# A change to a kernel

A Trainium2 kernel in raw Bass. Each change is traced through the code before it is run; then its result is given, and at the end why.

## The inputs

The reference program's inputs, by name, type and shape:

~~~text
x: float32 [128, 32, 256]
ctx_1024: float32 [128, 257, 256]
L0_xattn_Wq: float32 [256, 256]
L0_xattn_bq: float32 [256]
L0_xattn_Wk: float32 [256, 256]
L0_xattn_bk: float32 [256]
L0_xattn_Wv: float32 [256, 256]
L0_xattn_bv: float32 [256]
L0_xattn_Wo: float32 [256, 256]
L0_xattn_bo: float32 [256]
L0_attn_q_w: float32 [256, 256]
L0_attn_q_b: float32 [256]
L0_attn_k_w: float32 [256, 256]
L0_attn_k_b: float32 [256]
L0_attn_v_w: float32 [256, 256]
L0_attn_v_b: float32 [256]
L0_attn_o_w: float32 [256, 256]
L0_attn_o_b: float32 [256]
L0_attn_qn_scale: float32 [256]
L0_attn_kn_scale: float32 [256]
L0_ffn_gate_w: float32 [256, 8]
L0_ffn_gate_b: float32 [8]
L0_ffn_w1: float32 [8, 256, 1024]
L0_ffn_b1: float32 [8, 1024]
L0_ffn_w2: float32 [8, 1024, 256]
L0_ffn_b2: float32 [8, 256]
~~~

## The kernel

This version passes the check below. Parts that the changes do not touch are left out, as marked.

~~~python
from contextlib import ExitStack
import numpy as np
import concourse.bass as bass
from concourse import mybir
F32 = mybir.dt.float32
F32R = mybir.dt.float32r
BF16 = mybir.dt.bfloat16
I32 = mybir.dt.int32
ALU = mybir.AluOpType
ACT = mybir.ActivationFunctionType
AX = mybir.AxisListType
P = 128
B, L, D = 128, 32, 256
S = 257
SM = 256
H, HD = 16, 16
C = D // P
TB = P // L
T = B * L // P
HH = H // C
MT = H * L // P
E, CAP, F = 8, 160, 1024
FT = F // P
CR = CAP - P
ROW = 2 * D + 2
SCALE = 1.0 / np.sqrt(HD)
# ... lines 27 to 33 left out
def constants():
# ... lines 35 to 51 left out
    put("token", (E * CAP + p)[:, None])
    put("mhalf", -0.5)
    put("sentinel", 0.0)
# ... lines 55 to 60 stand in the diff
def floor0(count):
    return max(count, 0)
def build(nc, a, out):
    ctx = ExitStack()
    with ctx:
        def sb(name, shape, dt=F32):
            return ctx.enter_context(nc.sbuf_tensor(name, shape, dt))
# ... lines 68 to 72 left out
        wq, wk, wv, wo, av, ao = (sb(n, [P, C, D]) for n in ("wq", "wk", "wv", "wo", "av", "ao"))
        aqk = sb("aqk", [P, C, 2 * D])
        gw = sb("gw", [P, C, E])
        const = sb("const", [P, NCONST])
        wk_p, wv_p, av_p = (sb(n, [P, 2, C, D], F32R) for n in ("wk_p", "wv_p", "av_p"))
        b_qz = sb("b_qz", [P, C, 2])
        aqk_p = sb("aqk_p", [P, 2, C, 2 * D], F32R)
# ... lines 80 to 84 left out
        r_qk = sb("r_qk", [P, 2 * D])
        r_g = sb("r_g", [P, E])
        ctxT = sb("ctxT", [P, 2, C, 2, S])
# ... lines 88 to 97 left out
        att = sb("att", [P, C, P])
        xr, x1, x1b, y1, sq = (sb(n, [P, D]) for n in ("xr", "x1", "x1b", "y1", "sq"))
        y1T_p = sb("y1T_p", [P, 2, C, P], F32R)
        qk, qkc, qks = sb("qk", [P, 2 * D]), sb("qkc", [P, 2 * D]), sb("qks", [P, 2 * D])
        qkT = sb("qkT", [P, 2 * C, P])
        qbd2 = sb("qbd2", [P, C, HH, P])
        v2a = sb("v2a", [P, H, HD + 1])
        th, tabs, sneg = (sb(n, [P, 2 * D]) for n in ("th", "tabs", "sneg"))
        ssum, rsum2 = sb("ssum", [P, H]), sb("rsum2", [P, H])
        att2n, att2 = sb("att2n", [P, D]), sb("att2", [P, C, P])
        row = sb("row", [P, ROW])
        y2T = sb("y2T", [P, C, P])
# ... lines 110 to 113 left out
        msq, mse, rrms = sb("msq", [P, 1]), sb("mse", [P, 1]), sb("rrms", [P, 1])
        logit, lm, nlm, ex, se = (sb(n, [P, w]) for n, w in (("logit", E), ("lm", 1), ("nlm", 1), ("ex", E), ("se", 1)))
        eqr, top, oh = sb("eqr", [P, E]), sb("top", [P, 1]), sb("oh", [P, E], BF16)
# ... lines 117 to 124 stand in the diff
        ffb = sb("ffb", [P, E * (FT + C)])
        b1 = ffb[:, 0:E * FT].rearrange("p (e t) -> p e t", e=E)
        b2 = ffb[:, E * FT:E * (FT + C)].rearrange("p (e c) -> p e c", e=E)
# ... lines 128 to 134 left out
        score = ps("score", [P, MT, 512])
        kps, vps = ps("kps", [P, 2 * SM]), ps("vps", [P, C, D])
        shared = ps("shared", [P, 512])
        gather = ps("gather", [P, C, 2, P])
        sh_c = shared[:, 0:C * P].rearrange("p (c n) -> p c n", c=C)
        spare = score[:, 1, 0:C * P]
# ... lines 141 to 147 stand in the diff
            pt_done pta_evac ptb_evac pv_done ext_step
            xrb_done o1_ps x1_step x1_done x1_pow y1_done sq_done rms_step rrms_done x1b_done y1t_ps
# ... lines 150 to 156 stand in the diff
            settled""".split()
        s = {n: sem(n) for n in names}
        ctx_in = [sem("ctx_in0"), sem("ctx_in1")]
        block = ctx.enter_context(nc.Block())
        def settle(eng):
            eng.sem_inc(s["settled"], 1)
        def load_paired(eng, dst, src, done):
            for n in range(C):
                for e in range(C):
# ... lines 166 to 175 stand in the diff
            return k["sin"].rearrange("p (d o) -> p d o", o=2)[:, :, o].unsqueeze(1).to_broadcast([P, 2 * H, HD // 2])
        def once(t, n=0):
            return t == n
        def norms_ahead(i):
            return i <= T - 3
        @block.sync
        def _(sp):
            def load_ctx(t, r):
                sp.wait_ge(s["ctx_parts"], floor0(TB * (t - 1) + 2 * r + 2))
# ... lines 185 to 218 left out
            def body(i, half):
# ... lines 220 to 239 left out
                if s1:
                    if once(i, 1):
                        sp.wait_ge(s["zeroed"], 1)
                    sp.wait_ge(s["qkT_done"], i)
                    send_diag(lambda h: qkT[HD * h:HD * (h + 1), 0:C, :],
                              lambda h: qbd2[HD * h:HD * (h + 1), :, h, :], "qbd2_in")
                if i <= T - 3:
                    load_ctx(i + 2, 1)
# ... lines 248 to 256 stand in the diff
                sp.dma_start(b_[:, r, :], slots[bass.ds(CAP * e + P, CR), columns]).then_inc(s[f"{done}{r}"], 16)
            for r in range(2):
# ... lines 259 to 279 left out
        def _(pe):
            mm = nc.tensor.matmul
# ... lines 282 to 291 left out
                    last = nc.tensor.transpose(sh_c[:, c], xn[:, c * P:(c + 1) * P], k["ident"])
# ... lines 293 to 342 left out
            def transpose_probs(t, j, c):
                pe.wait_ge(s["norm_done"], 2 * (TB * t + j) + c + 1)
                for g in range(2):
                    for n in range(2):
                        at = n * HH * L + g * P
# ... lines 348 to 350 left out
            def weighted_values(t, j):
                b = TB * t + j
                pe.wait_ge(s["v_evac"], b + 1)
                if j == 0:
                    pe.wait_ge(s["ext_step"], floor0(2 * t))
                for c in range(C):
                    pe.wait_ge(s["ptb_evac" if c else "pta_evac"], b + 1)
                    for g in range(4):
                        for n in range(2):
                            last = mm(gather[32 * g:32 * g + 32, c, :, j * L:(j + 1) * L],
                                      vv[:, b_slot(j), n, c * P + 32 * g:c * P + 32 * g + 32],
# ... lines 362 to 371 stand in the diff
                for c in range(C):
                    last = nc.tensor.transpose(to[:, c], x[:, c * P:(c + 1) * P], k["ident"])
                last.then_inc(s[done], 1)
            def project_qk(t):
# ... lines 376 to 383 left out
            def project_v2(t, lo, hi):
                pe.wait_ge(s["y1T_parts"], t + 1)
                steps = [(c, x, y) for c in range(C) for x, y in PASSES]
                for c, x, y in steps[lo:hi]:
                    last = mm(spare, y1T_p[:, x, c, :], av_p[:, y, c, :],
                              start=(c, x) == (0, LO), stop=(c, y) == (C - 1, LO))
                if hi == 6:
                    last.then_inc(s["v2_ps"], 1)
            def transpose_qk(t):
                pe.wait_ge(s["rope_done"], t + 1)
# ... lines 394 to 409 stand in the diff
                        pe.wait_ge(s["zeroed"], 2)
# ... lines 411 to 424 stand in the diff
                pe.wait_ge(s["seen_done"], t + 1)
# ... lines 426 to 435 stand in the diff
            turn("xnT_done", 1)
            transpose_queries(0)
# ... lines 438 to 445 left out
            def body(i, half):
                q, xa, s1, s2 = stages(i)
                t1, t2 = i - 1, i - 2
                t3 = (t2 - 1) if i >= 3 else None
                between = {
                    (0, 1): s2 and (lambda: (turn("relu_done", t2 + 1), scores2(t2))),
# ... lines 452 to 458 stand in the diff
                                     s1 and (spare_free(xa, i, 1), transpose_rows(y1, "y1_done", t1, "y1t_ps", spare_c)),
                                     t3 is not None and (spare_free(xa, i, 1, 1), positions(t3))),
                    (1, 4): s2 and (lambda: self_values(t2, range(11, H))),
# ... lines 462 to 468 stand in the diff
                    (3, 3): s1 and (lambda: (spare_free(xa, i, 3), project_v2(t1, 0, 2))),
                    (3, 4): lambda: (s1 and project_v2(t1, 2, 6), s2 and (turn("logit_done", t2 + 1), gate(t2))),
# ... lines 471 to 474 left out
                for j in range(TB):
# ... lines 476 to 491 left out
                    short(j, 4)
                    if xa:
# ... lines 494 to 505 stand in the diff
            turn("dt_evac", 0)
            def transpose_dispatched(i, r):
# ... lines 508 to 511 left out
                    nc.tensor.transpose(dps[:, c, 0:P], y_a[:, r, c * P:(c + 1) * P], k["ident"])
# ... lines 513 to 521 left out
                    nc.tensor.transpose(kps[:, c * P:(c + 1) * P], eo[:, c, 0:P], k["ident"])
                    last = nc.tensor.transpose(vps[0:CR, 0, c * P:(c + 1) * P], eo[:, c, P:CAP], k["ident"])
# ... lines 524 to 559 left out
        def _(act):
# ... lines 561 to 569 left out
            def copy_rows(dst, src, ready, t, done):
                act.wait_ge(s[ready], t + 1)
                af(dst, src, ACT.Copy).then_inc(s[done], 1)
# ... lines 573 to 592 left out
            def keys(t, r, c):
# ... lines 594 to 596 left out
                af(kT[:, r, c, :, 0:SM], kps[:, :].rearrange("p (j s) -> p j s", j=2), ACT.Identity, bias=b_k[:, c:c + 1],
                   scale=1.0).then_inc(s["k_evac"], 1)
# ... lines 599 to 610 left out
            def probsT(t, j):
                b = TB * t + j
                if j == 2:
                    act.wait_ge(s["pt_done"], 2 * b + 1)
                    af(probT[:, 0, :, :].rearrange("p n x -> p (n x)"), score[:, 0, :], ACT.Copy).then_inc(s["pta_evac"], 1)
                act.wait_ge(s["pt_done"], 2 * b + 2)
                af(probT[:, 1, :, :].rearrange("p n x -> p (n x)"), score[:, 2, :], ACT.Copy).then_inc(s["ptb_evac"], 1)
            def rows_hi(t):
                act.wait_ge(s["y1t_ps"], t + 1)
                act.wait_ge(s["v2_ps"], t)
                af(y1T_p[:, HI], spare_c, ACT.Copy).then_inc(s["y1T_hi"], 1)
            def squares(t):
# ... lines 623 to 633 stand in the diff
            def sigmoid_exp(t):
                act.wait_ge(s["relu_done"], t + 1)
                af(sneg[:, :], sneg[:, :], ACT.Exp, scale=float(-SCALE)).then_inc(s["sneg_exp"], 1)
            def gate_exp(t):
                act.wait_ge(s["logit_done"], t + 1)
                act.wait_ge(s["route_step"], floor0(4 * t))
                af(ex[:, :], logit[:, :], ACT.Exp, bias=nlm[:, 0:1], scale=1.0, accum_out=se[:, 0:1]).then_inc(s["ex_done"], 1)
# ... lines 641 to 658 left out
            def body(i, half):
                q, xa, s1, s2 = stages(i)
                t1, t2 = i - 1, i - 2
                for j in range(TB):
# ... lines 663 to 697 left out
                    if j == 0 and s2:
                        sigmoid_abs(t2)
                    if xa:
# ... lines 701 to 712 stand in the diff
                for f in range(FT):
                    if f % 3 == 0:
                        act.wait_ge(s["h_ps"], 3 * e + f // 3 + 1)
                    af(hid[:, f, :], hps[f // 3][:, f % 3, :], ACT.Gelu_apprx_tanh,
                       bias=b1[:, bass.ds(e, 1), f:f + 1].rearrange("p a b -> p (a b)"), scale=1.0).then_inc(s["hid_done"], 1)
# ... lines 718 to 721 left out
        def _(dve):
# ... lines 723 to 739 left out
            def norm_x(t):
                dve.wait_ge(s["xq_in"], 16 * (t + 1))
                norm_stats(xq[:, :], "q", "xn_stat", 3 * t)
                dve.wait_ge(s["xn_pow"], t)
                v.tensor_scalar(ve["q"][:, :], mv["q"][:, 1:2], 1e-5, None, ALU.add).then_inc(s["xn_stat"], 1)
# ... lines 745 to 778 left out
                v.tensor_copy(probT[:, 0, :, :].rearrange("p n x -> p (n x)"), score[:, 0, :]).then_inc(s["pta_evac"], 1)
# ... lines 780 to 789 left out
                v.scalar_tensor_tensor(att[:, :, :], gather[:, :, 1, :], k["odd"], att[:, :, :], ALU.mult, ALU.add
                                       ).then_inc(s["ext_step"], 1)
# ... lines 792 to 796 left out
            def residual1(t):
                dve.wait_ge(s["o1_ps"], t + 1)
                dve.wait_ge(s["xrb_done"], t + 1)
                dve.wait_ge(s["x1b_done"], t)
                v.tensor_tensor(x1[:, :], shared[:, 0:D], xr[:, :], ALU.add).then_inc(s["x1_step"], 1)
            def residual1_stats(t):
                dve.wait_ge(s["x1_step"], 3 * t + 1)
                v.bn_stats(stat["1"][:, :], x1[:, :]).then_inc(s["x1_step"], 1)
            def residual1_mean(t):
                dve.wait_ge(s["x1_step"], 3 * t + 2)
                settle(dve)
                v.bn_aggr(mv["1"][:, :], stat["1"][:, :]).then_inc(s["x1_step"], 1)
                dve.wait_ge(s["x1_step"], 3 * t + 3)
                v.tensor_scalar(ve["1"][:, :], mv["1"][:, 1:2], 1e-5, None, ALU.add).then_inc(s["x1_done"], 1)
            def norm1(t):
                dve.wait_ge(s["x1_pow"], t + 1)
                v.tensor_scalar(y1[:, :], x1[:, :], mv["1"][:, 0:1], rstd["1"][:, 0:1], ALU.subtract, ALU.mult
                                ).then_inc(s["y1_done"], 1)
            def rows_lo(t):
                dve.wait_ge(s["y1T_hi"], t + 1)
                v.tensor_tensor(y1T_p[:, LO], spare_c, y1T_p[:, HI].bitcast(F32), ALU.subtract).then_inc(s["y1T_parts"], 1)
# ... lines 818 to 829 left out
            def rope_add(t):
                dve.wait_ge(s["qkc_done"], t + 1)
                dve.wait_ge(s["qks_done"], t + 1)
                v.tensor_tensor(qk[:, :], qkc[:, :], qks[:, :], ALU.add).then_inc(s["rope_done"], 1)
            def evac_v2(t):
                dve.wait_ge(s["v2_ps"], t + 1)
                v.tensor_tensor(v2a[:, :, 0:HD], spare.rearrange("p (h d) -> p h d", d=HD),
                                r_v2[:, :].rearrange("p (h d) -> p h d", d=HD), ALU.add).then_inc(s["v2_done"], 1)
            def sigmoid_product(t):
# ... lines 839 to 862 stand in the diff
                dve.wait_ge(s["x2_step"], 3 * t + 2)
                settle(dve)
# ... lines 865 to 878 stand in the diff
            def choose(t):
                dve.wait_ge(s["route_step"], 4 * t + 2)
# ... lines 881 to 891 stand in the diff
                dve.wait_ge(s["cum_ps"], t + 1)
                dve.wait_ge(s["oh_done"], t + 1)
                v.tensor_tensor(cumoh[:, :], counts, oh[:, :], ALU.mult).then_inc(s["cum_read"], 1)
                v.tensor_tensor(seen[:, :], seen[:, :], oh[:, :], ALU.add).then_inc(s["seen_done"], 1)
                dve.wait_ge(s["cum_read"], t + 1)
                v.tensor_reduce(pos[:, :], cumoh[:, :], AX.X, ALU.add).then_inc(s["pos_done"], 1)
            v.memset(qbd2[:], 0.0).then_inc(s["zeroed"], 1)
# ... lines 899 to 925 left out
            def body(i, half):
# ... lines 927 to 994 left out
                if s2:
                    norm2(t2)
# ... lines 997 to 1014 stand in the diff
                dve.wait_ge(s["dt_ps"], e + 1)
                dve.wait_ge(s["h_ps"], floor0(3 * e))
# ... lines 1017 to 1045 left out
        def _(pool):
            g = nc.gpsimd
            def power(n, ready, count, t, done):
                pool.wait_ge(s[ready], count)
                g.tensor_tensor(rstd[n][:, :], ve[n][:, :], k["mhalf"], ALU.pow).then_inc(s[done], 1)
            def residual_bias(t):
                pool.wait_ge(s["xr_in"], 16 * (t + 1))
                g.tensor_tensor(xr[:, :], xr[:, :], r_o[:, :], ALU.add).then_inc(s["xrb_done"], 1)
            def rms(t):
                pool.wait_ge(s["sq_done"], t + 1)
                settle(pool)
                g.tensor_scalar(mse[:, :], msq[:, :], 1e-8, None, ALU.add).then_inc(s["rms_step"], 1)
                pool.wait_ge(s["rms_step"], t + 1)
                g.tensor_tensor(rrms[:, :], mse[:, :], k["mhalf"], ALU.pow).then_inc(s["rrms_done"], 1)
            def residual_bias2(t):
                pool.wait_ge(s["y1_done"], t + 1)
                pool.wait_ge(s["x2_step"], floor0(3 * (t - 1) + 1))
                g.tensor_tensor(x1b[:, :], x1[:, :], r_o2[:, :], ALU.add).then_inc(s["x1b_done"], 1)
# ... lines 1064 to 1092 stand in the diff
                pool.wait_ge(s["route_step"], 4 * (t + 1))
                settle(pool)
# ... lines 1095 to 1101 stand in the diff
                t1, t2 = i - 1, i - 2
                if once(i):
                    power("q", "xn_stat", 6, 1, "xn_pow")
# ... lines 1105 to 1111 left out
                if s2:
                    power("2", "x2_done", t2 + 1, t2, "x2_pow")
                if norms_ahead(i):
# ... lines 1115 to 1123 stand in the diff
                    settle(pool)
                    for rows, res in ((x_a, fa), (x_b, fb)):
                        g.indirect_dma_start(out=out, out_offset=bass.IndirectOffsetOnAxis(
# ... lines 1127 to 1129 left out
def kernel(x, ctx_1024, L0_xattn_Wq, L0_xattn_bq, L0_xattn_Wk, L0_xattn_bk, L0_xattn_Wv, L0_xattn_bv, L0_xattn_Wo,
# ... lines 1131 to 1135 left out
    ctxT = np.asarray(ctx_1024).transpose(2, 0, 1)
# ... lines 1137 to 1154 left out
~~~

## The check

Each version is built for the chip and then run in the instruction-level simulator with its race detector on. The run must end, and the outputs must be finite and agree with the reference within bounds. A version can fail by a data race, a semaphore race, a deadlock, NaN or inf, wrong values, a read of memory that it has not written, or a refusal by the build. The simulator fills memory that was never written with NaN and refuses most reads of bytes that still belong to an earlier tile.

## Change 1, to the kernel above

~~~diff
--- before.py
+++ after.py
@@ -55,6 +55,7 @@
     t[:, CONST["sentinel"][0]] = np.full(P, 1 << 20, np.int32).view(np.float32)
     return t
 PASSES = ((1, 0), (0, 0), (0, 1))
+HOLDS = (8, 3, 0, 5, 2, 4, 2, 3, 24)
 HI, LO = 0, 1
 def paired(x):
     return x.rearrange("p (m e x) -> p e m x", m=4, e=C)
@@ -117,8 +118,7 @@
         seen = sb("seen", [P, E], BF16)
         cumoh, pos = sb("cumoh", [P, E]), sb("pos", [P, 1])
         first, slot, off, kept, slotf = (sb(n, [P, 1]) for n in ("first", "slot", "off", "kept", "slotf"))
-        away, token = sb("away", [P, 1]), sb("token", [P, 1])
-        sloti = sb("sloti", [P, 1], I32)
+        sloti, sloti_a, sloti_z = (sb(n, [P, 1], I32) for n in ("sloti", "sloti_a", "sloti_z"))
         w1 = sb("w1", [P, 2, C, F])
         w2 = sb("w2", [P, 2, FT, D])
         ffb_rows = sb("ffb_rows", [E * (FT + C), P])
@@ -141,7 +141,14 @@
         spare2_c = score[:, 3, 0:C * P].rearrange("p (c n) -> p c n", c=C)
         spare_c = spare.rearrange("p (c n) -> p c n", c=C)
         counts = score[:, 3, C * P:C * P + E]
-        sh_heads = shared[:, 0:H * (HD + 1)].rearrange("p (h d) -> p h d", d=HD + 1)
+        sh_heads, k_heads, s_heads = (x[:, 0:H * (HD + 1)].rearrange("p (h d) -> p h d", d=HD + 1)
+                                      for x in (shared, kps, score[:, 2, :]))
+        A, Z = T - 2, T - 1
+        half_c = score[:, 2, 0:P]
+        last_c = vps[:, 0, :].rearrange("p (c n) -> p c n", c=C)
+        halves2 = shared[:, 0:D], score[:, 2, 0:D]
+        chunks = vps[:, 0, 0:P], spare[:, 0:P]
+        row_z = ctxT[:, 0, 0].rearrange("p j s -> p (j s)")
         names = """const_in wq_in wkv_in weights_in bf_consts scaled zeroed last_in nlast_done bk_done vlast_done last_ps
             xq_in bq_in xr_in xn_stat xn_pow xn_done qt_ps xnT_done q_ps qT_done bq_done
             k_done k_evac v_done v_evac s_done max_done exp_done rsum_done norm_done
@@ -150,7 +157,7 @@
             qk_ps qk_done qkc_done qks_done rope_done v2_ps v2_done qkt_ps qkT_done qbd2_in s2_ps sig_flat
             pv2_ps ssum_step att2n_done at2_ps att2_done o2_ps x2_step x2_done x2_pow y2_done x2_out
             y2t_ps y2T_done g_ps route_step logit_done ex_done oh_done cum_ps pos_step cum_read seen_done pos_done
-            slot_step slot_done sent slots_init slots_zero away_done top_done
+            slot_step slot_done sent slots_init slots_zero top_done qbd_act qbd_dve sloti_done
             th_done relu_done tabs_done sneg_exp
             y_in0 y_in1 x_in0 x_in1 w1_in0 w1_in1 w2_in0 w2_in1 ffb_in ffb_ps ffb_done wk_in wv_in dt_ps dt_evac h_ps hid_done eo_ps eo_done et_ps fin_done fin_out0 fin_out1
             wparts_hi wparts_done ctx_hi ctx_parts y1T_hi y1T_parts
@@ -166,10 +173,10 @@
                     eng.dma_start(dst[:, n, e * P:(e + 1) * P].rearrange("p (m x) -> p m x", m=4),
                                   paired(src[n * P:(n + 1) * P, :])[:, e]).then_inc(s[done], 16)
         def tiles(body):
-            for i in range(T + 2):
+            for i in range(T):
                 body(i, i % 2)
         def stages(i):
-            return i <= T - 2, i <= T - 1, 1 <= i <= T, 2 <= i
+            return i <= T - 2, i <= T - 1, 1 <= i, 2 <= i
         def pairs(x):
             return x[:, :].rearrange("p (h d o) -> p h d o", d=HD // 2, o=2)
         def sines(o):
@@ -248,9 +255,13 @@
                 if once(i, 2):
                     load_experts()
                 if s2:
-                    sp.wait_ge(s["x2_done"], i - 1)
-                    sp.dma_start(out[bass.ds(P * (i - 2), P), :], row[:, D:2 * D]).then_inc(s["x2_out"], 16)
+                    store_x2(i - 2, row)
+            def store_x2(t, src):
+                sp.wait_ge(s["x2_done"], t + 1)
+                sp.dma_start(out[bass.ds(P * t, P), :], src[:, D:2 * D]).then_inc(s["x2_out"], 16)
             tiles(body)
+            store_x2(A, row)
+            store_x2(Z, row_z)
             sp.wait_ge(s["sent"], 16 * T)
             def load_rows(e, r, a_, b_, columns, done):
                 sp.dma_start(a_[:, r, :], slots[bass.ds(CAP * e, P), columns]).then_inc(s[f"{done}{r}"], 16)
@@ -362,10 +373,10 @@
                                       probT[:, c, n, 2 * L * g:2 * L * (g + 1)].rearrange("p (h q) -> p h q", h=2),
                                       start=n == 0, stop=n == 1)
                 last.then_inc(s["pv_done"], 1)
-            def project_out(x, w, ready, count, t, done):
+            def project_out(x, w, ready, count, done, to=shared):
                 pe.wait_ge(s[ready], count)
                 for c in range(C):
-                    last = mm(shared[:, 0:D], x[:, c, :], w[:, c, :], start=c == 0, stop=c == C - 1)
+                    last = mm(to[:, 0:D], x[:, c, :], w[:, c, :], start=c == 0, stop=c == C - 1)
                 last.then_inc(s[done], 1)
             def transpose_rows(x, ready, t, done, to):
                 pe.wait_ge(s[ready], t + 1)
@@ -394,16 +405,16 @@
                 for c in range(2 * C):
                     last = nc.tensor.transpose(shared[:, c * P:(c + 1) * P], qk[:, c * P:(c + 1) * P], k["ident"])
                 last.then_inc(s["qkt_ps"], 1)
-            def scores2(t):
-                pe.wait_ge(s["qbd2_in"], 16 * HH * (t + 1))
+            def scores2(t, to=shared):
+                pe.wait_ge(s["qbd2_in"], 16 * HH * min(t + 1, Z))
                 for c in range(C):
                     for j in range(TB):
-                        last = mm(shared[32 * j:32 * j + 32, c * D:(c + 1) * D], qkT[:, C + c, 32 * j:32 * j + 32],
+                        last = mm(to[32 * j:32 * j + 32, c * D:(c + 1) * D], qkT[:, C + c, 32 * j:32 * j + 32],
                                   qbd2[:, c, :, 32 * j:32 * j + 32], start=True, stop=True)
                 last.then_inc(s["s2_ps"], 1)
-            def self_values(t, heads):
+            def self_values(t, heads, to=shared, bank="shared", ends=(H - 1,)):
                 if heads[0] == 0:
-                    turn("att2n_done", t + 1)
+                    turn("att2n_done", t + len(ends), bank)
                     pe.wait_ge(s["sig_flat"], t + 1)
                     pe.wait_ge(s["v2_done"], t + 1)
                     if once(t):
@@ -411,14 +422,14 @@
                 for h in heads:
                     for j in range(TB):
                         rows = slice(32 * j, 32 * j + 32)
-                        last = mm(shared[rows, h * (HD + 1):(h + 1) * (HD + 1)], th[rows, h * L:(h + 1) * L], v2a[rows, h, :],
+                        last = mm(to[rows, h * (HD + 1):(h + 1) * (HD + 1)], th[rows, h * L:(h + 1) * L], v2a[rows, h, :],
                                   start=True, stop=True)
-                if heads[-1] == H - 1:
+                if heads[-1] in ends:
                     last.then_inc(s["pv2_ps"], 1)
-            def gate(t):
+            def gate(t, to=shared):
                 pe.wait_ge(s["y2T_done"], t + 1)
                 for c in range(C):
-                    last = mm(shared[:, 0:E], y2T[:, c, :], gw[:, c, :], start=c == 0, stop=c == C - 1)
+                    last = mm(to[:, 0:E], y2T[:, c, :], gw[:, c, :], start=c == 0, stop=c == C - 1)
                 last.then_inc(s["g_ps"], 1)
             def positions(t):
                 pe.wait_ge(s["oh_done"], t + 1)
@@ -426,10 +437,10 @@
                 pe.wait_ge(s["bf_consts"], 2)
                 mm(counts, tri_bf[:, :], oh[:, :], start=True, stop=False)
                 mm(counts, ones_bf[:, :], seen[:, :], start=False, stop=True).then_inc(s["cum_ps"], 1)
-            reader = ["const_in", 16]
-            def turn(sem_name, count):
-                pe.wait_ge(s[reader[0]], reader[1])
-                reader[:] = sem_name, count
+            reader = {"shared": ("const_in", 16), "kps": ("k_evac", C * B // 2)}
+            def turn(sem_name, count, bank="shared"):
+                pe.wait_ge(s[reader[bank][0]], reader[bank][1])
+                reader[bank] = sem_name, count
             def spare_free(xa, t, j, c=0):
                 if xa:
                     pe.wait_ge(s["exp_done"], 2 * (TB * t + j) + c + 1)
@@ -452,7 +463,7 @@
                     (0, 2): once(i) and (lambda: (turn("vlast_done", C), last_rows())),
                     (0, 3): xa and (lambda: keys(i, 1, 1, 0, 1)),
                     (0, 4): s1 and (lambda: (turn("x1_step", 3 * t1 + 1),
-                                             project_out(att, wo, "ext_step", 2 * t1 + 2, t1, "o1_ps"))),
+                                             project_out(att, wo, "ext_step", 2 * t1 + 2, "o1_ps"))),
                     (1, 0): q and (lambda: (turn("xnT_done", i + 2), transpose_queries(i + 1))),
                     (1, 1): s2 and (lambda: self_values(t2, range(0, 6))),
                     (1, 2): lambda: (s2 and self_values(t2, range(6, 11)),
@@ -462,7 +473,7 @@
                     (2, 0): s1 and (lambda: (turn("qk_done", t1 + 1), project_qk(t1))),
                     (2, 1): s2 and (lambda: (spare_free(xa, i, 2), transpose_rows(att2n, "att2n_done", t2, "at2_ps", spare_c))),
                     (2, 4): s2 and (lambda: (turn("x2_step", 3 * t2 + 1),
-                                             project_out(att2, ao, "att2_done", t2 + 1, t2, "o2_ps"))),
+                                             project_out(att2, ao, "att2_done", t2 + 1, "o2_ps"))),
                     (3, 0): s1 and (lambda: (turn("qkT_done", t1 + 1), transpose_qk(t1))),
                     (3, 1): q and (lambda: (turn("qT_done", i + 2), project_queries(i + 1))),
                     (3, 2): s2 and (lambda: (spare_free(xa, i, 3, 1), transpose_rows(row, "y2_done", t2, "y2t_ps", spare2_c))),
@@ -494,12 +505,82 @@
                         weighted_values(i, j)
             def transpose_biases():
                 pe.wait_ge(s["ffb_in"], 32)
-                pe.wait_ge(s["k_evac"], C * B // 2)
+                pe.wait_ge(s["v_evac"], B)
                 n = E * (FT + C)
-                nc.tensor.transpose(kps[:, 0:n], ffb_rows[:, :], k["ident"][0:n, 0:n]).then_inc(s["ffb_ps"], 1)
+                nc.tensor.transpose(vps[:, 1, 0:n], ffb_rows[:, :], k["ident"][0:n, 0:n]).then_inc(s["ffb_ps"], 1)
+            def transpose_half(c0, to, count):
+                pe.wait_ge(s["rope_done"], count)
+                for c in range(C):
+                    last = nc.tensor.transpose(to[c], qk[:, (c0 + c) * P:(c0 + c + 1) * P], k["ident"])
+                last.then_inc(s["qkt_ps"], 1)
+            def transpose_chunk(x, c, ready, count, to, done):
+                pe.wait_ge(s[ready], count)
+                nc.tensor.transpose(to, x[:, c * P:(c + 1) * P], k["ident"]).then_inc(s[done], 1)
+            def hold(n):
+                for _ in range(n):
+                    mm(score[:, 0, :], wk_p[:, HI, 0, 0:P], aqk_p[:, HI, 0, :], start=True, stop=True)
+            def drain():
+                turn("relu_done", A + 1, "kps")
+                scores2(A, kps)
+                transpose_biases()
+                pe.wait_ge(s["pta_evac"], B)
+                pe.wait_ge(s["ptb_evac"], B)
+                turn("x1_step", 3 * Z + 1)
+                project_out(att, wo, "ext_step", 2 * Z + 2, "o1_ps")
+                hold(HOLDS[0])
+                pe.wait_ge(s["v2_done"], A + 1)
+                transpose_rows(y1, "y1_done", Z, "y1t_ps", spare_c)
+                self_values(A, range(0, 6), kps, "kps")
+                turn("qk_done", Z + 2)
+                project_qk(Z)
+                self_values(A, range(6, 11), kps, "kps")
+                positions(A - 1)
+                hold(HOLDS[1])
+                pe.wait_ge(s["ffb_done"], 1)
+                transpose_half(0, (half_c, last_c[:, 1, :]), Z + 1)
+                self_values(A, range(11, H), kps, "kps")
+                project_v2(Z, 0, 6)
+                turn("qkT_done", Z + 1)
+                transpose_half(C, (sh_c[:, 0, :], sh_c[:, 1, :]), Z + 2)
+                hold(HOLDS[2])
+                pe.wait_ge(s["qbd_dve"], HH)
+                transpose_rows(att2n, "att2n_done", A, "at2_ps", last_c)
+                turn("relu_done", Z + 2)
+                pe.wait_ge(s["qbd_act"], HH)
+                for c in range(C):
+                    for j in range(TB):
+                        last = mm(halves2[c][32 * j:32 * j + 32, :], qkT[:, C + c, 32 * j:32 * j + 32],
+                                  qbd2[:, c, :, 32 * j:32 * j + 32], start=True, stop=True)
+                last.then_inc(s["s2_ps"], 1)
+                hold(HOLDS[3])
+                self_values(Z, range(0, 8), ends=(7, H - 1))
+                turn("x2_step", 3 * A + 1, "kps")
+                project_out(att2, ao, "att2_done", A + 1, "o2_ps", kps)
+                self_values(Z, range(8, H), score[:, 2, :])
+                transpose_chunk(att2n, 0, "att2n_done", Z + 1, chunks[0], "at2_ps")
+                hold(HOLDS[4])
+                transpose_chunk(att2n, 1, "att2n_done", Z + 2, chunks[1], "at2_ps")
+                turn("x2_step", 3 * Z + 1)
+                for c in range(C):
+                    pe.wait_ge(s["att2_done"], Z + 1 + c)
+                    last = mm(shared[:, 0:D], att2[:, c, :], ao[:, c, :], start=c == 0, stop=c == C - 1)
+                last.then_inc(s["o2_ps"], 1)
+                transpose_rows(row, "y2_done", A, "y2t_ps", spare2_c)
+                hold(HOLDS[5])
+                turn("logit_done", A + 1, "kps")
+                gate(A, kps)
+                hold(HOLDS[6])
+                positions(A)
+                pe.wait_ge(s["y2T_done"], A + 1)
+                transpose_rows(row_z, "y2_done", Z, "y2t_ps", spare2_c)
+                turn("logit_done", Z + 1)
+                gate(Z)
+                hold(HOLDS[7])
+                pe.wait_ge(s["cum_read"], Z)
+                positions(Z)
+                hold(HOLDS[8])
             tiles(body)
-            transpose_biases()
-            positions(T - 1)
+            drain()
             hps = [score[:, m, 0:3 * CAP].rearrange("p (f n) -> p f n", f=3) for m in range(3)]
             dps = shared[:, 0:C * CAP].rearrange("p (c n) -> p c n", c=C)
             ops_ = score[:, 3, 0:C * CAP].rearrange("p (c n) -> p c n", c=C)
@@ -623,11 +704,11 @@
                 act.wait_ge(s["y1_done"], t + 1)
                 act.wait_ge(s["rms_step"], t)
                 af(sq[:, :], y1[:, :], ACT.Square, scale=float(1 / np.sqrt(D)), accum_out=msq[:, 0:1]).then_inc(s["sq_done"], 1)
-            def sigmoid_tanh(t):
+            def sigmoid_tanh(t, at=shared):
                 act.wait_ge(s["s2_ps"], t + 1)
                 act.wait_ge(s["pv2_ps"], t)
-                af(th[:, :], shared[:, :], ACT.Tanh, scale=float(SCALE / 2)).then_inc(s["th_done"], 1)
-                af(sneg[:, :], shared[:, :], ACT.Relu, scale=-1.0).then_inc(s["relu_done"], 1)
+                af(th[:, :], at[:, :], ACT.Tanh, scale=float(SCALE / 2)).then_inc(s["th_done"], 1)
+                af(sneg[:, :], at[:, :], ACT.Relu, scale=-1.0).then_inc(s["relu_done"], 1)
             def sigmoid_abs(t):
                 act.wait_ge(s["th_done"], t + 1)
                 af(tabs[:, :], th[:, :], ACT.Abs).then_inc(s["tabs_done"], 1)
@@ -701,12 +782,48 @@
                         probsT(i, j)
                     if j == 0 and s2:
                         sigmoid_exp(t2)
+            def query_blocks():
+                act.wait_ge(s["qkt_ps"], Z + 1)
+                act.wait_ge(s["s2_ps"], A + 1)
+                for h in range(HH):
+                    r = slice(32 * (h // 2), 32 * (h // 2) + 32)
+                    af(qbd2[r, 0, h, :], half_c[r], ACT.Copy, scale=k["odd" if h % 2 else "even"][r]
+                       ).then_inc(s["qbd_act"], 1)
+            def copy_chunk(dst, src, ready, count, done):
+                act.wait_ge(s[ready], count)
+                af(dst, src, ACT.Copy).then_inc(s[done], 1)
+            def drain():
+                gate_exp(A - 1)
+                sigmoid_tanh(A, kps)
+                sigmoid_abs(A)
+                sigmoid_exp(A)
+                act.wait_ge(s["ffb_ps"], 1)
+                af(ffb[:, :], vps[:, 1, 0:E * (FT + C)], ACT.Copy).then_inc(s["ffb_done"], 1)
+                rows_hi(Z)
+                squares(Z)
+                query_blocks()
+                copy_chunk(qkT[:, C:2 * C, :], sh_c, "qkt_ps", Z + 2, "qkT_done")
+                act.wait_ge(s["s2_ps"], T)
+                act.wait_ge(s["pv2_ps"], Z)
+                for c in range(C):
+                    act.wait_ge(s["relu_done"], Z + c)
+                    af(th[:, c * D:(c + 1) * D], halves2[c], ACT.Tanh, scale=float(SCALE / 2)).then_inc(s["th_done"], 1)
+                act.wait_ge(s["relu_done"], Z + 2)
+                af(sneg[:, :], sneg[:, :], ACT.Exp, scale=float(-SCALE)).then_inc(s["sneg_exp"], 1)
+                act.wait_ge(s["o2_ps"], A)
+                copy_rows(att2[:, :, :], last_c, "at2_ps", A, "att2_done")
+                act.wait_ge(s["o2_ps"], A + 1)
+                for c in range(C):
+                    copy_chunk(att2[:, c, :], chunks[c], "at2_ps", Z + 1 + c, "att2_done")
+                copy_rows(y2T[:, :, :], spare2_c, "y2t_ps", A, "y2T_done")
+                gate_exp(A)
+                act.wait_ge(s["g_ps"], A + 1)
+                copy_rows(y2T[:, :, :], spare2_c, "y2t_ps", Z, "y2T_done")
+                gate_exp(Z)
             tiles(body)
-            gate_exp(T - 1)
+            drain()
             hps = [score[:, m, 0:3 * CAP].rearrange("p (f n) -> p f n", f=3) for m in range(3)]
             af(gelu_table[:, :], k["ones"][:, 0:1], ACT.Gelu_apprx_tanh)
-            act.wait_ge(s["ffb_ps"], 1)
-            af(ffb[:, :], kps[:, 0:E * (FT + C)], ACT.Copy).then_inc(s["ffb_done"], 1)
             act.wait_ge(s["ffb_done"], 1)
             def hidden(e):
                 act.wait_ge(s["eo_ps"], e)
@@ -839,24 +956,27 @@
                 dve.wait_ge(s["sneg_exp"], t + 1)
                 dve.wait_ge(s["tabs_done"], t + 1)
                 v.scalar_tensor_tensor(th[:, :], tabs[:, :], 1.0, sneg[:, :], ALU.add, ALU.mult).then_inc(s["sig_flat"], 1)
-            def inverse2(t):
+            def inverse2(t, at=sh_heads):
                 dve.wait_ge(s["pv2_ps"], t + 1)
-                v.tensor_scalar(ssum[:, :], sh_heads[:, :, HD], 2e-8, None, ALU.add).then_inc(s["ssum_step"], 1)
+                v.tensor_scalar(ssum[:, :], at[:, :, HD], 2e-8, None, ALU.add).then_inc(s["ssum_step"], 1)
                 dve.wait_ge(s["ssum_step"], 2 * t + 1)
                 v.reciprocal(rsum2[:, :], ssum[:, :]).then_inc(s["ssum_step"], 1)
-            def weigh2(t):
+            def weigh2(t, at=sh_heads):
                 dve.wait_ge(s["ssum_step"], 2 * t + 2)
                 dve.wait_ge(s["at2_ps"], t)
-                v.tensor_tensor(att2n[:, :].rearrange("p (h d) -> p h d", d=HD), sh_heads[:, :, 0:HD],
+                v.tensor_tensor(att2n[:, :].rearrange("p (h d) -> p h d", d=HD), at[:, :, 0:HD],
                                 rsum2[:, :].unsqueeze(2).to_broadcast([P, H, HD]), ALU.mult).then_inc(s["att2n_done"], 1)
-            def residual2(t):
+            def residual2(t, at=shared, row=row):
                 dve.wait_ge(s["o2_ps"], t + 1)
                 if once(t):
                     dve.wait_ge(s["slots_zero"], 16 * (E * CAP // P))
-                dve.wait_ge(s["sent"], 16 * t)
-                dve.wait_ge(s["x2_out"], 16 * t)
-                v.tensor_tensor(row[:, D:2 * D], shared[:, 0:D], x1b[:, :], ALU.add).then_inc(s["x2_step"], 1)
-            def residual2_stats(t):
+                if t < Z:
+                    dve.wait_ge(s["sent"], 16 * t)
+                    dve.wait_ge(s["x2_out"], 16 * t)
+                else:
+                    dve.wait_ge(s["x1b_done"], T)
+                v.tensor_tensor(row[:, D:2 * D], at[:, 0:D], x1b[:, :], ALU.add).then_inc(s["x2_step"], 1)
+            def residual2_stats(t, row=row):
                 dve.wait_ge(s["x2_step"], 3 * t + 1)
                 v.bn_stats(stat["2"][:, :], row[:, D:2 * D]).then_inc(s["x2_step"], 1)
             def residual2_mean(t):
@@ -865,14 +985,14 @@
                 v.bn_aggr(mv["2"][:, :], stat["2"][:, :]).then_inc(s["x2_step"], 1)
                 dve.wait_ge(s["x2_step"], 3 * t + 3)
                 v.tensor_scalar(ve["2"][:, :], mv["2"][:, 1:2], 1e-5, None, ALU.add).then_inc(s["x2_done"], 1)
-            def norm2(t):
+            def norm2(t, row=row):
                 dve.wait_ge(s["x2_pow"], t + 1)
                 v.tensor_scalar(row[:, 0:D], row[:, D:2 * D], mv["2"][:, 0:1], rstd["2"][:, 0:1], ALU.subtract, ALU.mult
                                 ).then_inc(s["y2_done"], 1)
-            def logits(t):
+            def logits(t, at=shared):
                 dve.wait_ge(s["g_ps"], t + 1)
                 dve.wait_ge(s["ex_done"], t)
-                v.tensor_tensor(logit[:, :], shared[:, 0:E], r_g[:, :], ALU.add).then_inc(s["route_step"], 1)
+                v.tensor_tensor(logit[:, :], at[:, 0:E], r_g[:, :], ALU.add).then_inc(s["route_step"], 1)
                 dve.wait_ge(s["route_step"], 4 * t + 1)
                 v.tensor_reduce(lm[:, :], logit[:, :], AX.X, ALU.max).then_inc(s["route_step"], 1)
                 v.tensor_reduce(nlm[:, :], logit[:, :], AX.X, ALU.max, negate=True).then_inc(s["logit_done"], 1)
@@ -881,11 +1001,11 @@
                 v.scalar_tensor_tensor(eqr[:, :], logit[:, :], lm[:, 0:1], k["rank"], ALU.is_equal, ALU.mult
                                        ).then_inc(s["route_step"], 1)
                 dve.wait_ge(s["route_step"], 4 * t + 3)
-                dve.wait_ge(s["slot_done"], t)
+                dve.wait_ge(s["slot_done"], min(t, A))
                 v.tensor_reduce(top[:, :], eqr[:, :], AX.X, ALU.max).then_inc(s["top_done"], 1)
                 dve.wait_ge(s["top_done"], t + 1)
                 v.tensor_scalar(oh[:, :], eqr[:, :], top[:, 0:1], None, ALU.is_equal).then_inc(s["oh_done"], 1)
-            def gate_weight(t):
+            def gate_weight(t, row=row):
                 dve.wait_ge(s["ex_done"], t + 1)
                 v.reciprocal(row[:, 2 * D:2 * D + 1], se[:, :]).then_inc(s["route_step"], 1)
             def position(t):
@@ -997,18 +1117,129 @@
                 if xa:
                     normalise(i, 3)
                     probsT(i, 3)
+                if norms_ahead(i):
+                    norm_x(i + 2)
                 if s1:
                     evac_v2(t1)
-                if norms_ahead(i):
-                    norm_x(i + 2)
                 if s2:
                     logits(t2)
                 if once(i):
                     setup_parts()
+            def half(x, g):
+                return x[:, g * D:(g + 1) * D]
+            def rotate_half(g):
+                def heads(x):
+                    return half(x, g).rearrange("p (h d) -> p h d", d=HD)
+                def pair(x, o):
+                    return half(x, g).rearrange("p (h d o) -> p h d o", d=HD // 2, o=2)[:, :, :, o]
+                def sine(o):
+                    return k["sin"].rearrange("p (d o) -> p d o", o=2)[:, :, o].unsqueeze(1).to_broadcast([P, H, HD // 2])
+                dve.wait_ge(s["qk_ps"], T)
+                dve.wait_ge(s["rrms_done"], T)
+                v.scalar_tensor_tensor(half(qk, g), half(shared, g), rrms[:, 0:1], half(r_qk, g), ALU.mult, ALU.add
+                                       ).then_inc(s["qk_done"], 1)
+                dve.wait_ge(s["qk_done"], T + g)
+                v.tensor_tensor(heads(qkc), heads(qk), k["cos"].unsqueeze(1).to_broadcast([P, H, HD]), ALU.mult
+                                ).then_inc(s["qkc_done"], 1)
+                for o in range(2):
+                    last = v.tensor_tensor(pair(qks, o), pair(qk, 1 - o), sine(o), ALU.mult)
+                last.then_inc(s["qks_done"], 1)
+                dve.wait_ge(s["qkc_done"], T + g)
+                dve.wait_ge(s["qks_done"], T + g)
+                v.tensor_tensor(half(qk, g), half(qkc, g), half(qks, g), ALU.add).then_inc(s["rope_done"], 1)
+            def query_blocks():
+                dve.wait_ge(s["qkt_ps"], T)
+                dve.wait_ge(s["s2_ps"], A + 1)
+                for h in range(HH):
+                    r = slice(32 * (h // 2), 32 * (h // 2) + 32)
+                    v.tensor_scalar(qbd2[r, 1, h, :], last_c[r, 1, :], k["odd" if h % 2 else "even"][r], None, ALU.mult
+                                    ).then_inc(s["qbd_dve"], 1)
+            def sigmoid_parts():
+                dve.wait_ge(s["s2_ps"], T)
+                dve.wait_ge(s["sig_flat"], Z)
+                for c in (1, 0):
+                    dve.wait_ge(s["th_done"], Z + 1 - c)
+                    v.tensor_scalar(sneg[:, c * D:(c + 1) * D], halves2[c], -1.0, 0.0, ALU.mult, ALU.max
+                                    ).then_inc(s["relu_done"], 1)
+                evac_v2(Z)
+                dve.wait_ge(s["th_done"], Z + 2)
+                v.scalar_tensor_tensor(tabs[:, :], th[:, :], -1.0, th[:, :], ALU.mult, ALU.max).then_inc(s["tabs_done"], 1)
+                dve.wait_ge(s["sneg_exp"], T)
+                dve.wait_ge(s["tabs_done"], T)
+                v.scalar_tensor_tensor(th[:, :], tabs[:, :], 1.0, sneg[:, :], ALU.add, ALU.mult).then_inc(s["sig_flat"], 1)
+            def weigh_half(c):
+                h = slice(HH * c, HH * (c + 1))
+                at, x = 2 * Z + 2 * c, (sh_heads, s_heads)[c]
+                dve.wait_ge(s["pv2_ps"], T + c)
+                v.tensor_scalar(ssum[:, h], x[:, h, HD], 2e-8, None, ALU.add).then_inc(s["ssum_step"], 1)
+                dve.wait_ge(s["ssum_step"], at + 1)
+                v.reciprocal(rsum2[:, h], ssum[:, h]).then_inc(s["ssum_step"], 1)
+                dve.wait_ge(s["ssum_step"], at + 2)
+                dve.wait_ge(s["at2_ps"], Z)
+                v.tensor_tensor(att2n[:, c * P:(c + 1) * P].rearrange("p (h d) -> p h d", d=HD), x[:, h, 0:HD],
+                                rsum2[:, h].unsqueeze(2).to_broadcast([P, HH, HD]), ALU.mult).then_inc(s["att2n_done"], 1)
+            def slot_base(t, row):
+                n = 6 * (t - A)
+                dve.wait_ge(s["top_done"], t + 1)
+                dve.wait_ge(s["slot_done"], A)
+                v.tensor_scalar(row[:, 2 * D + 1:ROW].bitcast(I32), k["token"], float(P * t - E * CAP), None, ALU.add
+                                ).then_inc(s["sloti_done"], 1)
+                v.tensor_scalar(slotf[:, :], top[:, :], -float(CAP), float(E * CAP - 1 - P * t), ALU.mult, ALU.add
+                                ).then_inc(s["sloti_done"], 1)
+                dve.wait_ge(s["sloti_done"], n + 2)
+                v.tensor_tensor(first[:, :], slotf[:, :], k["token"], ALU.subtract).then_inc(s["sloti_done"], 1)
+            def slot_number(t, to):
+                n = 6 * (t - A)
+                dve.wait_ge(s["pos_done"], t + 1)
+                dve.wait_ge(s["sloti_done"], n + 3)
+                v.tensor_tensor(off[:, :], first[:, :], pos[:, :], ALU.add).then_inc(s["sloti_done"], 1)
+                dve.wait_ge(s["sloti_done"], n + 4)
+                v.scalar_tensor_tensor(kept[:, :], pos[:, :], float(CAP), off[:, :], ALU.is_le, ALU.mult
+                                       ).then_inc(s["sloti_done"], 1)
+                dve.wait_ge(s["sloti_done"], n + 5)
+                v.scalar_tensor_tensor(to[:, :], kept[:, :], float(P * t), k["token"], ALU.add, ALU.add
+                                       ).then_inc(s["sloti_done"], 1)
+            def drain():
+                extract(Z)
+                choose(A - 1)
+                gate_weight(A - 1)
+                residual1(Z)
+                residual1_stats(Z)
+                residual1_mean(Z)
+                sigmoid_product(A)
+                norm1(Z)
+                rows_lo(Z)
+                rotate_half(0)
+                position(A - 1)
+                rotate_half(1)
+                query_blocks()
+                inverse2(A, k_heads)
+                weigh2(A, k_heads)
+                sigmoid_parts()
+                weigh_half(0)
+                residual2(A, kps)
+                residual2_stats(A)
+                weigh_half(1)
+                residual2_mean(A)
+                norm2(A)
+                residual2(Z, shared, row_z)
+                residual2_stats(Z, row_z)
+                residual2_mean(Z)
+                logits(A, kps)
+                choose(A)
+                norm2(Z, row_z)
+                slot_base(A, row)
+                gate_weight(A)
+                position(A)
+                slot_number(A, sloti_a)
+                logits(Z)
+                choose(Z)
+                slot_base(Z, row_z)
+                gate_weight(Z, row_z)
+                position(Z)
+                slot_number(Z, sloti_z)
             tiles(body)
-            choose(T - 1)
-            gate_weight(T - 1)
-            position(T - 1)
+            drain()
             dps = shared[:, 0:C * CAP]
             ops_ = score[:, 3, 0:C * CAP].rearrange("p (c n) -> p c n", c=C)
             def dispatched(e):
@@ -1064,29 +1295,26 @@
             def slot_numbers(t):
                 pool.wait_ge(s["top_done"], t + 1)
                 settle(pool)
-                g.tensor_scalar(first[:, :], top[:, :], -float(CAP), float(E * CAP - 1), ALU.mult, ALU.add
+                g.tensor_scalar(first[:, :], top[:, :], -float(CAP), float(E * CAP - 1 - P * t), ALU.mult, ALU.add
                                 ).then_inc(s["slot_step"], 1)
-                g.tensor_scalar(token[:, :], away[:, :], -float(E * CAP), None, ALU.add).then_inc(s["slot_step"], 1)
+                g.tensor_scalar(slotf[:, :], k["token"], float(P * t - E * CAP), None, ALU.add).then_inc(s["slot_step"], 1)
                 pool.wait_ge(s["slot_step"], 7 * t + 2)
+                g.tensor_copy(row[:, 2 * D + 1:ROW].bitcast(I32), slotf[:, :]).then_inc(s["slot_step"], 1)
+                g.tensor_tensor(slot[:, :], first[:, :], k["token"], ALU.subtract).then_inc(s["slot_step"], 1)
+                pool.wait_ge(s["slot_step"], 7 * t + 4)
                 pool.wait_ge(s["pos_done"], t + 1)
-                settle(pool)
-                g.tensor_copy(row[:, 2 * D + 1:ROW].bitcast(I32), token[:, :]).then_inc(s["slot_step"], 1)
-                g.tensor_tensor(slot[:, :], first[:, :], pos[:, :], ALU.add).then_inc(s["slot_step"], 1)
-                pool.wait_ge(s["slot_step"], 7 * t + 4)
-                g.tensor_tensor(off[:, :], slot[:, :], away[:, :], ALU.subtract).then_inc(s["slot_step"], 1)
+                g.tensor_tensor(off[:, :], slot[:, :], pos[:, :], ALU.add).then_inc(s["slot_step"], 1)
                 pool.wait_ge(s["slot_step"], 7 * t + 5)
                 settle(pool)
                 g.tensor_scalar(kept[:, :], pos[:, :], float(CAP), off[:, 0:1], ALU.is_le, ALU.mult).then_inc(s["slot_step"], 1)
                 pool.wait_ge(s["slot_step"], 7 * t + 6)
-                g.tensor_tensor(slotf[:, :], kept[:, :], away[:, :], ALU.add).then_inc(s["slot_step"], 1)
+                g.tensor_tensor(slotf[:, :], kept[:, :], k["token"], ALU.add).then_inc(s["slot_step"], 1)
                 pool.wait_ge(s["slot_step"], 7 * t + 7)
                 pool.wait_ge(s["sent"], 16 * t)
                 settle(pool)
-                g.tensor_copy(sloti[:, :], slotf[:, :]).then_inc(s["slot_done"], 1)
-                g.tensor_scalar(away[:, :], away[:, :], float(P), None, ALU.add).then_inc(s["away_done"], 1)
+                g.tensor_scalar(sloti[:, :], slotf[:, :], float(P * t), None, ALU.add).then_inc(s["slot_done"], 1)
                 pool.wait_ge(s["slot_done"], t + 1)
-                pool.wait_ge(s["away_done"], t + 2)
-            def send(t):
+            def send(t, sloti=sloti, row=row):
                 if once(t):
                     pool.wait_ge(s["slots_zero"], 16 * (E * CAP // P))
                 pool.wait_ge(s["y2_done"], t + 1)
@@ -1095,7 +1323,6 @@
                 g.indirect_dma_start(out=slots, out_offset=bass.IndirectOffsetOnAxis(sloti[:, 0:1], 0), in_=row[:, :],
                                      in_offset=None, bounds_check=E * CAP - 1, oob_is_err=False).then_inc(s["sent"], 16)
             pool.wait_ge(s["const_in"], 16)
-            g.tensor_copy(away[:, :], k["token"]).then_inc(s["away_done"], 1)
             power("q", "xn_stat", 3, 0, "xn_pow")
             def body(i, half):
                 q, xa, s1, s2 = stages(i)
@@ -1115,9 +1342,21 @@
                     power("q", "xn_stat", 3 * (i + 3), i + 2, "xn_pow")
                 if s1:
                     residual_bias2(t1)
+            def drain():
+                residual_bias(Z)
+                power("1", "x1_done", Z + 1, Z, "x1_pow")
+                rms(Z)
+                slot_numbers(A - 1)
+                send(A - 1)
+                power("2", "x2_done", A + 1, A, "x2_pow")
+                residual_bias2(Z)
+                power("2", "x2_done", Z + 1, Z, "x2_pow")
+                pool.wait_ge(s["sloti_done"], 6)
+                send(A, sloti_a)
+                pool.wait_ge(s["sloti_done"], 12)
+                send(Z, sloti_z, row_z)
             tiles(body)
-            slot_numbers(T - 1)
-            send(T - 1)
+            drain()
             for i in range(0, E // 2):
                 for r in range(2):
                     pool.wait_ge(s["fin_done"], 2 * i + r + 1)
~~~

### Trace

1. The hunks, in order.
 - `HOLDS`: nine filler counts.
 - Buffers: `away` and `token` go; `sloti_a` and `sloti_z` come.
 - Views: `k_heads` (kps), `s_heads` and `half_c` (score bank 2), `last_c` and `chunks` (vps, spare), `halves2`, and `row_z` over `ctxT[:, 0, 0]`.
 - Semaphores: `qbd_act`, `qbd_dve`, `sloti_done` in, `away_done` out.
 - `tiles`: T trips instead of T+2.
 - SP: `store_x2`.
 - PE: helpers take a target; `turn` is kept per bank; biases move to vps; new `drain`.
 - ACT: `query_blocks`, `copy_chunk`, `drain`.
 - DVE: parameterised helpers, half-tile work, slot numbers, `drain`; `norm_x` and `evac_v2` swap.
 - Pool: slot arithmetic without `away`, and `drain`.

2. Sizes: T=32, A=30, Z=31, B=128, C=2, HH=8. Trip 31 runs xa for 31, s1 for 30, s2 for 29 and positions(28). Left over are s1 of 31, s2 of 30 and 31, and positions 29 to 31. The drains name exactly these. Whether the omitted SP lines load `xr` for tile 31 inside trip 31, and whether omitted PE lines finish its last block there, is not printed.

3. Shared-bank chain on PE. The last body turn leaves ("logit_done", 30).
 - The drain turns then wait logit_done 30, x1_step 94, qk_done 33, qkT_done 32, relu_done 33, att2n_done 33, x2_step 94, and `turn("dt_evac", 0)` waits logit_done 32.
 - qk_done gets two increments for Z, giving 33. relu_done gets 31 from ACT and two from DVE, giving 33. att2n_done gets 31, then 32 and 33. All are reachable.

4. kps chain: k_evac 128 (32 tiles × 4), relu_done 31, att2n_done 31, x2_step 91. `self_values(A, ..., kps)` passes t + len(ends) = 31. For Z, ends=(7, 15) gives 33, and pv2_ps goes to 32 and 33, which `weigh_half` awaits as `T + c`. Closed.

5. `scores2(A)` waits 16·8·31 on `qbd2_in`; `send_diag` runs for i=1..31, so 31 groups exist. For Z, qbd2 is rebuilt on chip. Both writers wait `s2_ps` ≥ 31, so the old readers are done. Each head's 32-row block is masked by even or odd, covering 16 live rows and 16 zero rows. PE waits `qbd_act` 8 and `qbd_dve` 8. Starts 0/32/64/96 match between input and output.

6. Could tanh and relu of Z meet in one bank? DVE takes half 1 (bank 2) first, with th_done ≥ 31 already met. ACT takes half 0 (shared). ACT's half 1 waits relu_done 32 and DVE's half 0 waits th_done 32. Each needs only the other's first operation: no cycle, no overlap. `th` is overwritten only after pv2_ps 31, `sneg` after sig_flat 31.

7. vps and spare. The biases go to vps columns from 256 after v_evac 128; PE then waits ffb_done 1 before writing `last_c[:, 1]`. The transpose of att2n(A) waits qbd_dve 8. `chunks[0]` follows att2_done 31; `chunks[1]` follows att2n_done 33, which DVE posts after `evac_v2(Z)`. `hold` writes bank 0 after pta_evac 128, with initialised operands. Closed.

8. `row_z`: two times 257 is 514 = ROW. The columns come from norm2 (0:D), residual2 (D:2D), gate_weight (2D) and slot_base (2D+1), all before `send(Z, sloti_z, row_z)`, which waits sloti_done 12. The old ctxT readers feed keys and values long before `o2_ps` reaches 32.

9. Could residual2(Z) see an old x1b? It waits x1b_done 32. Pool posts this after x2_step 91, so x1b(A) was consumed first. Pool reaches it past x2_done 31, which residual2_mean(A) posts earlier on DVE. No deadlock. `ve["2"]` is rewritten after norm2(A) has waited x2_pow 31.

10. Slot arithmetic, DVE: first = −160·top − 1 − 128t − p; kept is that plus pos, or 0; `to` adds 128t + 1280 + p, giving 1279 − 160·top + pos, or an index ≥ 1280 that the bounds check drops. Values stay far below 2^24. sloti_done runs 1..6 and 7..12, matching n+2 to n+5. Pool's slot_step runs 7t+1..7t+7; slotf is rewritten only after its copy (count 7t+4 and later). DVE writes slotf and first after slot_done 30, Pool's last use.

11. route_step: after gate_weight(29) it is 120; A gives 121..124, Z 125..128. `gate_exp(Z)` waits 124, so `se` of A was read. `choose(Z)` waits min(31, 30), as Pool posts only 30. sent 480 for residual2(A) comes from send(29), which needs positions(29); PE issues that before anything needing residual2(A). No cycle.

12. Bank 3 at the end. PE issues `positions(A)` into `counts` (columns 256 to 263), then `pe.wait_ge(s["y2T_done"], A + 1)`, then transposes row_z into columns 0 to 255. DVE runs `norm2(Z, row_z)`, slot_base(A), gate_weight(A), then position(A), which reads `counts`. y2_done 32 is posted before that read, and the cum_read wait stands only before positions(Z). So the bank-3 transpose and the DVE read are unordered, and so are ACT's y2T copy and that read. The Trainium skill's PSUM page says two engines on one bank and quadrant at the same time raise PSUM_COLLISION, disjoint columns included.

13. Does it bite? Bytes are disjoint, so no value changes, and positions(A) has finished accumulating before the transpose touches the written-bits. In time, PE's two transposes can start as soon as norm2(Z) ends, while DVE still has three slot_base operations and a reciprocal before it waits for `counts`. The overlap is possible, not certain. ACT's copy beside the DVE read is read against read.

14. positions(Z) waits seen_done 32 and cum_read 31, and gate(Z) has waited y2T_done 32, so bank 3 has no reader then. The norm_x/evac_v2 swap adds no cycle: norm_x waits on xq_in and Pool's power of an earlier tile.

15. Weighing: counts, aliases and arithmetic close. The riskiest access is the row_z transpose into bank 3 beside the `counts` read; disjoint columns protect the bytes, and program distance, not a semaphore, separates them in time. If the check orders accesses by whole bank, this is a data race. The forecast leans to a pass, with that conflict as the main rival.

Verdict before the run: it passes the check (chance of passing: 62 in 100).

### Result

The version failed with a data race.

~~~text
PsumBankConflict: PSUM bank conflict (core 0): DVE READ(score) and the earlier PE WRITE(score) both use PSUM bank 3, partitions 0-31, and nothing orders them: the earlier instruction is PE instruction #9881 and engine DVE is only synchronized with PE instructions through #9879.
Prior Instruction I-13145 :  PE Matmult out=[dt.float32@score_set+1664:[[2048, 128], [1, 128]]] in=[dt.float32@const_set:[[717, 128], [1, 128]], dt.float32@ctxT_set+128:[[2056, 128], [1, 128]]] start_tensor_calc=True stop_tensor_calc=True is_transpose=True tile_size=(128, 128) tile_position=(0, 0)  update:S[y2t_ps]++1
Current Instruction I-22425 : DVE TensorTensor wait:S[oh_done]>=31 out=[dt.float32@cumoh_set:[[8, 128], [1, 8]]] in=[dt.float32@score_set+1792:[[2048, 128], [1, 8]], dt.bfloat16@oh_set:[[8, 128], [1, 8]]] op=AluOpType.mult  update:S[cum_read]++1
~~~

## Trying a fix

Step 12 found this fault. I-13145 is PE's transpose of `row_z` (`ctxT_set`) into score columns 128 to 255. I-22425 is `position(A)` reading `counts` at 256. PE's `cum_read` wait must precede that transpose, covering the later ACT copy too.

~~~diff
--- before.py
+++ after.py
@@ -573,9 +573,9 @@
                 positions(A)
                 pe.wait_ge(s["y2T_done"], A + 1)
+                pe.wait_ge(s["cum_read"], Z)
                 transpose_rows(row_z, "y2_done", Z, "y2t_ps", spare2_c)
                 turn("logit_done", Z + 1)
                 gate(Z)
                 hold(HOLDS[7])
-                pe.wait_ge(s["cum_read"], Z)
                 positions(Z)
                 hold(HOLDS[8])
~~~

`cum_read` reaches 31 when `position(A)` has read `counts`, so both PE transposes and ACT's later copy follow that read. DVE needs only `cum_ps` 31, `ex_done` 31 and earlier work to get there, none of it behind the moved wait, so no cycle appears. `positions(Z)` stays behind the wait in PE order. The main risk is a second fault later in the drain, in the slot numbers or the `row_z` alias. Chance of passing: 85 in 100.

The patched version passed the check.

The run confirms that the moved `cum_read` wait clears the conflict, though the version was not run on a chip. It cures the fault: both writes and ACT's copy of tile Z now follow the read of `counts`. It gives up the overlap of `row_z`'s transposes, and of `gate(Z)` behind them, with that read. Placing `position(A)` before `norm2(Z, row_z)` on DVE could have ordered them too, but was not tried.

## Why change 1 failed

The deciding rule is in the Trainium skill's PSUM page, and the check enforces it: two engines on one bank and quadrant need an order between them, even at disjoint columns. Before the change too, PE transposed tile 31's `row` after `positions(30)`; what kept that transpose from DVE's read of `counts` stands in lines that are left out. On a chip an overlap raises `PSUM_COLLISION` and can corrupt the read. That timing was not run.

The trace in hindsight. Step 12 found the pair and the missing order. Step 13 then went wrong: "Bytes are disjoint, so no value changes". The page cited in step 12 says that colliding readers mostly get wrong data, even at disjoint columns. Step 13's "read against read" is false comfort too, since reads by two engines collide as well. ACT's copy of tile Z waited on `y2t_ps` and `g_ps`, and neither followed DVE's read of `counts`.

Step 15 repeated the error with "disjoint columns protect the bytes". It made the verdict depend on whether accesses are ordered by whole bank, though the page already gives the rule by bank and quadrant. "Program distance" is no order. The printed `cum_read` wait, placed after the transposes, showed the gap before the run.

To carry over. When a drain reuses a PSUM bank for a transpose while another engine still has a small result to read there, require an order between the read and the transpose, such as a wait by the writer on the reader's semaphore, or another bank or quadrant. The same holds for two reads by different engines. Disjoint columns do not replace it.
